# A change to a kernel

A Trainium2 kernel in raw Bass. Each change is traced through the code before it is run; then its result is given, and at the end why.

## The inputs

From the reference program:

~~~python
kernel_name = 'mk_prb_d1_jaxref_r4_40b166'
_drawn_inputs = setup_inputs
def setup_inputs(seed: int=0):
    np.random.seed(seed)
    _w = jnp.asarray
    def _L0_attn_setup():
        import jax, jax.numpy as jnp
        import numpy as np
        import math
        FACTOR = 1
        key = jax.random.key(seed)
        x = jax.random.normal(key, (8, 128, 1024), dtype=jnp.float32)
        return {'x': x}
    _L0_attn_in = _L0_attn_setup()
    def _L0_ffn_setup():
        import jax, jax.numpy as jnp
        import numpy as np
        _TRIPLES = [(1, 2, 3), (1, 4, 5), (1, 7, 6), (2, 4, 6), (2, 5, 7), (3, 4, 7), (3, 6, 5)]
        def _oct_struct():
            S = np.zeros((8, 8, 8), np.float32)
            S[0, 0, 0] = 1.0
            for i in range(1, 8):
                S[0, i, i] = 1.0
                S[i, 0, i] = 1.0
                S[i, i, 0] = -1.0
            for a, b, c in _TRIPLES:
                for x, y, z in ((a, b, c), (b, c, a), (c, a, b)):
                    S[x, y, z] = 1.0
                    S[y, x, z] = -1.0
            return jnp.asarray(S)
        S_OCT = _oct_struct()
        N_EMBD = 1024
        HIDDEN = 2732
        def ternary_dequant(W):
            scale = jnp.mean(jnp.abs(W))
            Wq = scale * jnp.clip(jnp.round(W / scale), -1.0, 1.0)
            return W + jax.lax.stop_gradient(Wq - W)
        def oct_ternary_linear(xp, W):
            Wq = ternary_dequant(W)
            M = jnp.einsum('jik,jod->koid', S_OCT, Wq)
            return jnp.einsum('...id,koid->...ko', xp, M)
        key = jax.random.key(seed)
        k1, k2, k3, k4 = jax.random.split(key, 4)
        B, T = (2, 512)
        d8, h8 = (N_EMBD // 8, HIDDEN // 8)
        std_in = 1.0 / np.sqrt(N_EMBD)
        std_h = 1.0 / np.sqrt(HIDDEN)
        return {'x': jax.random.normal(k1, (B, T, N_EMBD), jnp.float32), 'w_gate': jax.random.normal(k2, (8, h8, d8), jnp.float32) * std_in, 'w_up': jax.random.normal(k3, (8, h8, d8), jnp.float32) * std_in, 'w_down': jax.random.normal(k4, (8, d8, h8), jnp.float32) * std_h}
    _L0_ffn_in = _L0_ffn_setup()
    _d = {'L0_attn_x': _L0_attn_in['x'], 'L0_ffn_w_gate': _L0_ffn_in['w_gate'], 'L0_ffn_w_up': _L0_ffn_in['w_up'], 'L0_ffn_w_down': _L0_ffn_in['w_down']}
    _x0 = _d['L0_attn_x']
    _d['L0_attn_x'] = jax.random.normal(jax.random.fold_in(jax.random.key(seed), 1), (1, 2048, 1024), dtype=_x0.dtype)
    del _x0
    return _d
def setup_inputs(seed=0):
    import zlib
    import numpy as np
    out = dict(_drawn_inputs(seed))
    spreads = {}
    factors = {}
    for name, (base, spread) in spreads.items():
        noise = np.random.default_rng([zlib.crc32(name.encode()), seed]).standard_normal(out[name].shape)
        drawn = base * np.exp(spread * noise) if base else spread * noise
        out[name] = jnp.asarray(drawn.astype(out[name].dtype))
    for name, factor in factors.items():
        out[name] = (out[name] * factor).astype(out[name].dtype)
    return out
~~~

## The kernel

This version passes the check below. Parts that the changes do not touch are left out, as marked.

~~~python
def octonion_ffn_attention_kernel(nc, x, w_gate, w_up, w_down, dft, lag, out):
    import concourse.bass as bass
    from concourse import mybir
    from contextlib import ExitStack
    F32, F16, I32 = mybir.dt.float32, mybir.dt.float16, mybir.dt.int32
    ALU, ACT, AX = mybir.AluOpType, mybir.ActivationFunctionType, mybir.AxisListType
    P = 128
    ROWS, D = x.shape
    NJ, HB, DB = w_gate.shape
    NC = 3
    CH = -(-HB // NC)
    WIDE = tuple(len(range(c, HB, NC)) for c in range(NC))
    T = 256
    NT = T // P
    G = ROWS // T
    NTILE = ROWS // P
    N_W = NJ * HB * DB
    EPS = 1e-5
    XS = 512.0
    HS = 2.0 ** -7
    POWER = 1.0 / 4096.0
    MARGIN = 112.0
    LAG_SCALE = 16.0
    NL = lag.shape[2]
    NQ = dft.shape[1]
    TOP = 6
    STEPS = 35
    UP_SPECTRAL = (((0, 0, 10), (0, 11, 12), (1, 1, 13), (1, 10, 11), (2, 4, 8), (2, 15, 14), (3, 5, 15), (3, 14, 9)),
                   ((0, 6, 12), (0, 7, 8), (1, 12, 13), (1, 13, 9), (2, 2, 14), (2, 3, 10), (3, 8, 15), (3, 9, 11)))
    UP_TERMS = (((0, 18, 1), (0, 19, 5), (1, 20, 3), (1, 23, 6), (2, 16, 2), (2, 21, 4), (3, 17, 7), (3, 22, 0)),
                ((0, 19, 1), (0, 20, 6), (1, 18, 4), (1, 23, 2), (2, 21, 0), (2, 22, 5), (3, 16, 7), (3, 17, 3)))
    DOWN_SPECTRAL = (((0, 2, 9), (0, 9, 13), (1, 3, 12), (1, 8, 8), (2, 6, 11), (2, 13, 15), (3, 7, 14), (3, 12, 10)),
                     ((0, 0, 15), (0, 11, 8), (1, 1, 9), (1, 10, 14), (2, 4, 13), (2, 15, 10), (3, 5, 11), (3, 14, 12)))
    DOWN_TERMS = (((0, 20, 2), (0, 23, 7), (1, 16, 1), (1, 17, 5), (2, 18, 3), (2, 21, 4), (3, 19, 6), (3, 22, 0)),
                  ((0, 21, 2), (0, 24, 4), (1, 19, 0), (1, 20, 7), (2, 22, 5), (2, 23, 1), (3, 18, 6), (3, 25, 3)))
    UP_EIGHTS = ((16, 0, 1, 1), (17, 1, 3, -1), (20, 4, 2, 1), (22, 6, 2, -1))
    DOWN_EIGHTS = ((16, 0, 4, 1), (20, 4, 2, -1), (22, 6, 2, 1), (24, 0, 2, -1))
    NS, NSD = 24, 26
    units = [("T", 0, 0), ("S", 0), ("X", 0, 0), ("X", 0, 1), ("T", 1, 0), ("S", 1)]
    units += [("G", 0, 0, 0), ("G", 0, 0, 1), ("U", 0, 0, 0), ("U", 0, 0, 1), ("T", 0, 1), ("T", 1, 1), ("F", 0)]
    units += [("G", 0, 1, 0), ("U", 0, 1, 0), ("G", 0, 1, 1), ("U", 0, 1, 1), ("T", 0, 2), ("T", 1, 2)]
    units += [("X", 1, 0), ("S", 2), ("X", 1, 1)]
    units += [("G", 0, 2, 0), ("U", 0, 2, 0), ("G", 0, 2, 1), ("U", 0, 2, 1), ("F", 1), ("T", 2, 0), ("T", 2, 1), ("T", 2, 2)]
    for g in range(1, G):
        for c in range(NC):
            units += [("G", g, c, 0), ("U", g, c, 0), ("G", g, c, 1), ("U", g, c, 1)]
            if c < 2:
                units += [("N", g - 1, c)]
                if g < G - 1:
                    units += [("X", g + 1, c)]
            elif g < G - 1:
                units += [("F", g + 1)]
        if g == G - 1:
            units += [("R",)]
    units += [("-", i) for i in range(4)] + [("N", G - 1, 0), ("N", G - 1, 1)]
    N = len(units)
    place = {u: n for n, u in enumerate(units)}
    def rank(kinds):
        return {u: i for i, u in enumerate(u for u in units if u[0] in kinds)}
    prod_no = rank("GUN")
    quad_no = rank("GUNX")
    x_no, f_no, t_no, s_no = rank("X"), rank("F"), rank("T"), rank("S")
    g_no, u_no, n_no = rank("G"), rank("U"), rank("N")
    LAST = len(u_no) - 1
    halves, free_after = {}, {}
    spare = [(i, None) for i in range(8)]
    for u in units:
        if u[0] == "G" and u[3] == 0:
            two = sorted(spare[:2])
# ... lines 70 to 90 left out
    with ctx:
        def sb(name, shape, dt):
            return ctx.enter_context(nc.sbuf_tensor(name, shape, dt))
        def sem(name):
            return ctx.enter_context(nc.semaphore(name))
        wg = sb("wg", [P, NC, NS, P], F16)
        wu = sb("wu", [P, NC, NS, P], F16)
        wd = sb("wd", [CH, NSD, NC, DB], F16)
        xop = sb("xop", [P, 2, 2 * NJ, 2, T], F16)
        hop = sb("hop", [P, 8, 2 * NJ, 2, P], F16)
        hx = sb("hx", [P, 4, 4, T], F32)
# ... lines 102 to 145 left out
        slow_acc = slow[:, 6 * D:7 * D]
        slow_junk = slow[:, 7 * D:8 * D]
        slow_mask = slow[:, 8 * D:9 * D]
        slow_top = slow[:, 9 * D:9 * D + 8]
        slow_neg = slow[:, 9 * D + 8:9 * D + 9]
        slow_st = slow[:, 9 * D + 16:9 * D + 32]
        acc = ctx.enter_context(nc.psum_tensor("acc", [P, 4, 2, 512], F32))
        def bank_pair(n, rows=P):
            return acc[0:rows, n % 4, :, :]
        x_in = [sem(f"x_in{t}") for t in range(NT)]; zx_in = [sem(f"zx_in{t}") for t in range(NT)]
        w_in = [sem(f"w_in{m}") for m in range(3)]; tab_in = sem("tab_in"); out_st = sem("out_st")
        const_done = sem("const_done"); pchain = sem("pchain"); zeroed = sem("zeroed"); row_zero = sem("row_zero"); padded = sem("padded"); table_in = sem("table_in")
        abs_done = [sem(f"abs_done{m}") for m in range(3)]
        total_mm = sem("total_mm"); total_read = sem("total_read"); thr_done = [sem(f"thr_done{m}") for m in range(3)]
        wt_mm = sem("wt_mm"); sign_done = sem("sign_done"); tern_done = sem("tern_done"); pairs_done = sem("pairs_done")
        slots_done = sem("slots_done"); eights_done = sem("eights_done"); scales_done = sem("scales_done")
        x_mm = sem("x_mm"); spec_mm = sem("spec_mm"); term_mm = sem("term_mm"); dft_mm = sem("dft_mm"); lag_mm = sem("lag_mm"); flag_mm = sem("flag_mm")
        copied = sem("copied"); l1_done = sem("l1_done"); y_done = sem("y_done")
        xhi_done = sem("xhi_done"); xhs_done = sem("xhs_done"); xlo_done = sem("xlo_done"); x_ready = sem("x_ready"); fold_done = sem("fold_done")
        silu_done = sem("silu_done"); h_done = sem("h_done"); hhi_done = sem("hhi_done"); h_free = sem("h_free")
        hpair_done = sem("hpair_done"); hs_done = sem("hs_done"); hhs_done = sem("hhs_done"); h_ready = sem("h_ready")
        sum_done = sem("sum_done"); mean_done = sem("mean_done"); var_done = sem("var_done");
        newton = sem("newton"); ln_done = sem("ln_done"); norm_done = sem("norm_done"); dot_done = sem("dot_done")
        power_done = sem("power_done"); bound_done = sem("bound_done"); z_done = sem("z_done"); tail_pair = sem("tail_pair"); tail_sum = sem("tail_sum"); tail_ready = sem("tail_ready"); out_done = sem("out_done")
        chain = sem("chain"); flag_sum = sem("flag_sum"); flag_done = sem("flag_done"); dve_tick = sem("dve_tick")
        s_sem = {n: sem("slow_" + n) for n in ("x_in", "ex_in", "dve", "act", "st", "ob")}
        s_lag = sem("slow_lag"); s_add = sem("slow_add")
        x_rows = x.rearrange("(n p) d -> n p d", p=P)
        out_rows = out.rearrange("(n p) d -> n p d", p=P)
        block = ctx.enter_context(nc.Block())
        def half_of(c_halves, first, level):
            a, b = c_halves
            return hop[0:CH, a:b + 1:b - a, first:first + 4, level, :]
        def by_tile(a):
            return a.rearrange("p i (b t) -> p b i t", t=P)
        @block.sync
        def _(sp):
            for t in range(NT):
                sp.dma_start(xr[:, t, :], x_rows[t, :, :]).then_inc(x_in[t], 16)
            for lo, hi in ((0, 96), (96, 112), (112, 113)):
                if lo == 96:
                    sp.wait_ge(row_zero, 2)
                sp.dma_start(stage[1][lo:hi, :].rearrange("p (j e) -> p j e", j=NJ),
                             w_up[:, NC * lo:NC * hi, :].rearrange("j (p c) d -> p j (c d)", c=NC)).then_inc(w_in[1], 16)
            sp.dma_start(stage[1][113:114, :].rearrange("p (j e) -> p j e", j=NJ)[:, :, 0:2 * DB],
                         w_up[:, NC * 113:HB, :].rearrange("j (p c) d -> p j (c d)", c=2)).then_inc(w_in[1], 16)
            sp.dma_start(down_stage, w_down.rearrange("j o h -> o j h")).then_inc(w_in[2], 16)
            sp.dma_start(dft_sb[:, :, :], dft).then_inc(tab_in, 16)
            sp.dma_start(lag_sb[:, :, :], lag).then_inc(tab_in, 16)
            def load_x(g):
                sp.wait_ge(x_mm, x_no["X", g - 1, 1] + 1)
                sp.wait_ge(dot_done, NT * g)
                for t in range(NT):
                    sp.dma_start(xr[:, t, :], x_rows[NT * g + t, :, :]).then_inc(x_in[t], 16)
            load_x(1)
            load_x(2)
            sp.wait_ge(slots_done, len(t_no))
            sp.wait_ge(eights_done, len(t_no))
            for t in range(NT):
                sp.dma_start(zx[:, t, :], x_rows[t, :, :]).then_inc(zx_in[t], 16)
            for g in range(G):
                for t in range(NT):
                    k = NT * g + t
                    sp.wait_ge(out_done, k + 1)
                    sp.dma_start(out_rows[k, :, :], zx[:, t, :]).then_inc(out_st, 16)
                    if g < G - 1:
                        sp.wait_ge(out_st, 16 * (k + 1))
                        sp.dma_start(zx[:, t, :], x_rows[k + NT, :, :]).then_inc(zx_in[t], 16)
                    if t == 0 and g + 3 < G:
                        load_x(g + 3)
            sp.wait_ge(out_st, 16 * NTILE)
            sp.nop()
        @block.tensor
        def _(pe):
            pe.wait_ge(const_done, 2)
            def bank_free(u):
                kind = u[0]
                if kind == "G":
                    pe.wait_ge(silu_done, g_no[u] + 1)
# ... lines 225 to 228 left out
                elif kind == "X":
                    pe.wait_ge(x_ready, x_no[u] + 1)
                elif kind == "F":
                    pe.wait_ge(bound_done, f_no[u] + 1)
# ... lines 233 to 238 left out
            def gate_up(n, u, which):
# ... lines 240 to 242 left out
                if which == 0:
                    seen = set()
                    for i, (s, slot, form) in enumerate(UP_SPECTRAL[Y]):
                        for level in range(2):
                            last = nc.tensor.matmul(acc[:, n % 4, s // 2, T * (s % 2):T * (s % 2 + 1)], wm[:, c, slot, :],
                                                    xop[:, g % 2, form, level, :], start=s // 2 not in seen, stop=i % 4 == 3 and level == 1)
                            seen.add(s // 2)
                    last.then_inc(spec_mm, 1)
                else:
                    for i, (s, slot, form) in enumerate(UP_TERMS[Y]):
                        for level in range(2):
                            last = nc.tensor.matmul(acc[:, n % 4, s // 2, T * (s % 2):T * (s % 2 + 1)], wm[:, c, slot, :],
                                                    xop[:, g % 2, form, level, :], start=False, stop=i % 4 == 3 and level == 1, skip_group_check=True)
                    last.then_inc(term_mm, 1)
            def down(n, u, which):
# ... lines 258 to 273 left out
            for n in range(N + 2):
                if n < N:
                    u = units[n]
                    kind = u[0]
                    if n >= 4:
                        bank_free(units[n - 4])
                    if kind in "GU":
                        if u[3] == 0 and u[1] == 0:
# ... lines 282 to 301 left out
                    elif kind == "F":
                        if u[1] == 0:
                            pe.wait_ge(tab_in, 32)
                        pe.wait_ge(fold_done, u[1] + 1)
                        pe.wait_ge(xhs_done, x_no["X", u[1], 0] + 1)
                        for m in range(NQ):
                            for q in range(NQ):
                                fold = xop[:, u[1] % 2, 9, 0, :] if q == 0 else fold1[:, :]
                                last = nc.tensor.matmul(acc[:, n % 4, 0, T * m:T * (m + 1)], dft_sb[:, q, P * m:P * (m + 1)], fold,
                                                        start=m == 0 and q == 0, stop=m == NQ - 1 and q == NQ - 1)
                        last.then_inc(dft_mm, 1)
                    elif kind == "T":
                        _, m, c = u
                        if c == 0:
                            pe.wait_ge(w_in[m], 64 if m < 2 else 16)
                        for j in range(NJ):
                            if m < 2:
# ... lines 319 to 330 left out
                if n >= 2:
                    u = units[n - 2]
                    if u[0] in "GU":
                        pe.wait_ge(y_done, 4 * quad_no[u] + 4)
# ... lines 335 to 346 left out
        def _(act):
            for lo, hi in ((0, 96), (96, 112), (112, 113)):
                if lo == 96:
                    act.wait_ge(row_zero, 1)
                act.dma_start(stage[0][lo:hi, :].rearrange("p (j e) -> p j e", j=NJ),
                              w_gate[:, NC * lo:NC * hi, :].rearrange("j (p c) d -> p j (c d)", c=NC)).then_inc(w_in[0], 16)
            act.dma_start(stage[0][113:114, :].rearrange("p (j e) -> p j e", j=NJ)[:, :, 0:2 * DB],
                          w_gate[:, NC * 113:HB, :].rearrange("j (p c) d -> p j (c d)", c=2)).then_inc(w_in[0], 16)
            act.wait_ge(const_done, 2)
            nc.scalar.activation(junk[:, 0:1], ones[:, 0:1], ACT.Silu).then_inc(table_in, 1)
            act.wait_ge(table_in, 1)
            def row_sum(g, t):
                k = NT * g + t
                act.wait_ge(x_in[t], 16 * (g + 1))
                if k:
                    act.wait_ge(sum_done, k)
                if g:
                    act.wait_ge(var_done, NT * g)
                nc.scalar.activation(junk[:, :], xr[:, t, :], ACT.Copy, accum_out=sm[:, k:k + 1]).then_inc(sum_done, 1)
                if t == NT - 1:
                    act.wait_ge(sum_done, k + 1)
                    nc.scalar.activation(nm[:, NT * g:NT * g + NT], sm[:, NT * g:NT * g + NT], ACT.Copy, scale=-1.0 / D).then_inc(mean_done, 1)
            def row_var(g, t):
                k = NT * g + t
                act.wait_ge(mean_done, g + 1)
                act.wait_ge(sum_done, NT * g + NT)
                if k:
                    act.wait_ge(var_done, k)
                nc.scalar.activation(junk[:, :], xr[:, t, :], ACT.Square, bias=nm[:, k:k + 1], accum_out=vr[:, k:k + 1]).then_inc(var_done, 1)
            def normalise(g, t):
                k = NT * g + t
                act.wait_ge(ln_done, g + 1)
                nc.scalar.activation(xr[:, t, :], xr[:, t, :], ACT.Identity, bias=nmrs[:, k:k + 1], scale=rs[:, k:k + 1]).then_inc(norm_done, 1)
            def absolute(m):
                act.wait_ge(w_in[m], 64 if m < 2 else 16)
                act.wait_ge(zeroed, 1)
                whole = NJ * NC * DB
                if m == 0:
                    nc.scalar.activation(abs_junk[0:CH, whole // 2:whole], stage[0][0:CH, whole // 2:whole], ACT.Abs, accum_out=asum[0:CH, 0, 1:2]).then_inc(abs_done[0], 1)
                elif m == 1:
                    act.wait_ge(abs_done[0], 2)
                    nc.scalar.activation(abs_junk[0:CH, 0:whole], stage[1][0:CH, :], ACT.Abs, accum_out=asum[0:CH, 1, 0:1]).then_inc(abs_done[1], 1)
                else:
                    act.wait_ge(abs_done[1], 1)
                    nc.scalar.activation(abs_junk[:, 0:NJ * HB], stage[2], ACT.Abs, accum_out=asum[:, 2, 0:1]).then_inc(abs_done[2], 1)
            def signs(n, u):
                _, m, c = u
                k = t_no[u]
                rows, cols = (P, WIDE[c]) if m < 2 else (WIDE[c], DB)
                act.wait_ge(wt_mm, k + 1)
                act.wait_ge(thr_done[m], 1)
                if k >= 2:
                    act.wait_ge(pairs_done, k - 1)
                    act.wait_ge(eights_done, k - 1)
                for b in range(2):
                    nc.scalar.activation(wt[k % 2][0:rows, 4 * b:4 * b + 4, 0:cols],
                                         acc[0:rows, n % 4, b, :].rearrange("p (j d) -> p j d", j=4)[:, :, 0:cols],
                                         ACT.Sign, bias=thr[0:rows, m:m + 1]).then_inc(sign_done, 1)
            def eights(u):
                _, m, c = u
                k = t_no[u]
                act.wait_ge(tern_done, 2 * k + 2)
                for slot, j, count, sign in UP_EIGHTS if m < 2 else DOWN_EIGHTS:
                    if m < 2:
                        dst = (wg, wu)[m][:, c, slot:slot + count, 0:WIDE[c]]
                        src = wt[k % 2][:, j:j + count, 0:WIDE[c]]
                    else:
                        dst = wd[0:WIDE[c], slot:slot + count, c, :]
                        src = wt[k % 2][0:WIDE[c], j:j + count, :]
                    last = nc.scalar.activation(dst, src, ACT.Copy, scale=8.0 * sign)
                last.then_inc(eights_done, 1)
            for n in range(N + 8):
                if 3 <= n < N + 3 and units[n - 3][0] == "U":
                    u = units[n - 3]
                    _, g, c, Y = u
                    m = u_no[u]
# ... lines 423 to 425 left out
                    nc.scalar.activation(half_of(halves[g, c], 4 * Y, 0), by_tile(hx[0:CH, m % 4, :, :]), ACT.Copy).then_inc(hhi_done, 1)
                if n >= 6 and n - 6 < N and units[n - 6][0] == "U":
                    u = units[n - 6]
                    _, g, c, Y = u
                    m = u_no[u]
                    if m < LAST:
                        act.wait_ge(hs_done, 2 * m + 2)
                        sums = hs[:, 0:4, :]
                    else:
                        act.wait_ge(tail_sum, 1)
                        sums = pk[0:CH, :, :, :].rearrange("p a b t -> p (a b) t")
                    nc.scalar.activation(half_of(halves[g, c], NJ + 4 * Y, 0), by_tile(sums), ACT.Copy).then_inc(hhs_done, 1)
                if n < N:
                    u = units[n]
                    kind = u[0]
                    if u == ("T", 0, 0):
                        row_sum(0, 0)
                        row_sum(0, 1)
                        row_var(0, 0)
                        row_var(0, 1)
                        absolute(0)
                        normalise(0, 0)
                    if kind in "GUNX":
                        q = quad_no[u]
                        if q >= 2:
                            act.wait_ge(l1_done, 4 * q - 4)
                        pair = bank_pair(n)
                        if kind == "X":
                            act.wait_ge(x_mm, x_no[u] + 1)
                            nc.scalar.activation(pk[:, q % 2, :, :], pair[:, :, T:2 * T], ACT.Copy, scale=XS).then_inc(copied, 1)
                            nc.scalar.activation(xop[:, u[1] % 2, 4 * u[2]:4 * u[2] + 4, 0, :], pair.rearrange("p b (i t) -> p (b i) t", t=T),
                                                 ACT.Copy, scale=XS).then_inc(xhi_done, 1)
                        else:
                            act.wait_ge(spec_mm, prod_no[u] + 1)
                            if kind == "N":
                                nc.scalar.activation(pk[:, q % 2, :, :].rearrange("p y (i t) -> p y i t", t=P),
                                                     pair.rearrange("p y (s t) -> p y s t", t=P)[:, :, 1::2, :], ACT.Copy).then_inc(copied, 1)
                            else:
                                nc.scalar.activation(pk[0:CH, q % 2, :, :], pair[0:CH, :, T:2 * T], ACT.Copy).then_inc(copied, 1)
                    if kind == "F":
                        act.wait_ge(dft_mm, f_no[u] + 1)
                        nc.scalar.activation(pw[:, :, :].rearrange("p m t -> p (m t)"), acc[:, n % 4, 0, :], ACT.Square, scale=POWER).then_inc(power_done, 1)
                    if u == ("T", 1, 0):
                        absolute(1)
                    if u == ("G", 0, 0, 0):
                        absolute(2)
                if 2 <= n < N + 2 and units[n - 2][0] == "G":
                    u = units[n - 2]
                    m = g_no[u]
                    pair = bank_pair(n - 2, CH)
                    act.wait_ge(term_mm, prod_no[u] + 1)
                    if m >= 4:
                        act.wait_ge(h_free, m - 3)
                    if m == 0:
                        act.wait_ge(scales_done, 1)
                        act.wait_ge(abs_done[2], 1)
                    four = pair.rearrange("p b (i t) -> p (b i) t", t=T)
                    if u[3] == 0:
                        nc.scalar.activation(hx[0:CH, m % 4, 0:3, :], four[:, 0:3, :], ACT.Silu, scale=gsc[0:CH, :])
                        nc.scalar.activation(hx[0:CH, m % 4, 3, :], four[:, 3, :], ACT.Silu, scale=ngsc[0:CH, :]).then_inc(silu_done, 1)
                    else:
                        nc.scalar.activation(hx[0:CH, m % 4, :, :], four, ACT.Silu, scale=gsc[0:CH, :]).then_inc(silu_done, 1)
                if 1 <= n <= N:
                    u = units[n - 1]
                    if u[0] == "X":
                        act.wait_ge(y_done, 4 * quad_no[u] + 4)
                        nc.scalar.activation(xop[:, u[1] % 2, NJ + 4 * u[2]:NJ + 4 * u[2] + 4, 0, :],
                                             bank_pair(n - 1).rearrange("p b (i t) -> p (b i) t", t=T), ACT.Copy).then_inc(xhs_done, 1)
                    if u[0] == "T":
                        signs(n - 1, u)
                        eights(u)
                    if u[0] == "N":
                        _, g, t = u
                        k = NT * g + t
                        act.wait_ge(zx_in[t], 16 * (g + 1))
                        nc.scalar.activation(zx[:, t, :], zx[:, t, :], ACT.Identity, bias=nmrs[:, k:k + 1], scale=onep[:, k:k + 1]).then_inc(z_done, 1)
                if n in sum_at:
                    row_sum(*sum_at[n])
                if n in var_at:
                    row_var(*var_at[n])
                if n in norm_at:
                    normalise(*norm_at[n])
            act.wait_ge(flag_done, 1)
            rows_left = act.value_load(flag[0:1, 0:1])
            with act.If(rows_left > 0):
                act.wait_ge(out_st, 16 * NTILE)
                with act.Fori(0, NTILE) as n:
                    act.dma_start(slow_x[:, :], x[bass.ds(P * n, P), :]).then_inc(s_sem["x_in"], 16)
                    act.dma_start(slow_out[:, :], out[bass.ds(P * n, P), :]).then_inc(s_sem["x_in"], 16)
                    act.wait_ge(s_sem["ex_in"], n + 1)
                    nc.scalar.activation(slow_w[:, :], slow_corr[:, :], ACT.Exp, bias=slow_neg[:, :]).then_inc(s_sem["act"], 1)
                    act.wait_ge(s_sem["ob"], n + 1)
                    act.dma_start(out[bass.ds(P * n, P), :], slow_out[:, :]).then_inc(s_sem["st"], 16)
                    act.wait_ge(s_sem["st"], 16 * n + 16)
                    act.nop()
            act.nop()
        @block.vector
        def _(dve):
            count = [0]
            def link(ins):
                count[0] += 1
                ins.then_inc(chain, 1)
                dve.wait_ge(chain, count[0])
            nc.vector.memset(asum[:, :, :], 0.0).then_inc(zeroed, 1)
            for wm in (wg, wu):
                nc.vector.memset(wm[:, :, :, WIDE[2]:P], 0.0).then_inc(padded, 1)
            dve.wait_ge(padded, 2)
            dve.wait_ge(zeroed, 1)
            def thresholds(n, m):
                dve.wait_ge(total_mm, m + 1)
                nc.vector.tensor_reduce(tot[:, m:m + 1], acc[:, n % 4, 0, 0:2], AX.X, ALU.add).then_inc(total_read, 1)
                dve.wait_ge(total_read, m + 1)
                nc.vector.tensor_scalar_mul(thr[:, m:m + 1], tot[:, m:m + 1], 0.5 / N_W).then_inc(thr_done[m], 1)
                dve.wait_ge(thr_done[m], 1)
            def up_scales():
                nc.vector.tensor_scalar_mul(gsc[:, :], thr[:, 0:1], 0.5 / XS)
                nc.vector.tensor_scalar_mul(ngsc[:, :], thr[:, 0:1], -0.5 / XS)
                link(nc.vector.reciprocal(hsc[:, :], thr[:, 0:1]))
                link(nc.vector.tensor_scalar_mul(nhsc[:, :], hsc[:, :], -HS / (8.0 * XS)))
                nc.vector.tensor_scalar_mul(hsc[:, :], hsc[:, :], HS / (8.0 * XS)).then_inc(scales_done, 1)
                dve.wait_ge(scales_done, 1)
            def out_scales():
                link(nc.vector.tensor_scalar(osc[:, :], thr[:, 0:1], thr[:, 1:2], 2.0 / HS, ALU.mult, ALU.mult))
                link(nc.vector.tensor_tensor(osc[:, :], osc[:, :], thr[:, 2:3], ALU.mult))
                link(nc.vector.tensor_scalar_mul(nosc[:, :], osc[:, :], -1.0))
            def weight_slots(n, u):
# ... lines 552 to 565 left out
                nc.vector.tensor_tensor(s[:, 0:3:2, :, :], two[:, :, 0, :, :], two[:, :, 1, :, :], ALU.add)
                nc.vector.tensor_tensor(s[:, 1:4:2, :, :], two[:, :, 0, :, :], two[:, :, 1, :, :], ALU.subtract).then_inc(pairs_done, 1)
                dve.wait_ge(pairs_done, k + 1)
                for op, (a, alu) in enumerate(((0, ALU.add), (0, ALU.subtract), (1, ALU.add), (1, ALU.subtract))):
                    if m < 2:
                        dst = (wg, wu)[m][:, c, 4 * op:4 * op + 4, 0:cols].rearrange("p (b v) d -> p b v d", b=2)
# ... lines 572 to 575 left out
            def dot(g, t):
                k = NT * g + t
                dve.wait_ge(norm_done, NT * g + NT)
                if k:
                    dve.wait_ge(dot_done, k)
                nc.vector.scalar_tensor_tensor(dj[:, :], xr[:, t, 0:D // 2], 1.0, xr[:, t, D // 2:D], ALU.mult, ALU.mult,
                                               accum_out=dots[:, k:k + 1]).then_inc(dot_done, 1)
            def bound():
                dve.wait_ge(bound_done, G)
                dve.wait_ge(ln_done, G)
                dve.wait_ge(dot_done, NTILE)
                link(nc.vector.tensor_tensor(hb[:, :], rs[:, :], rs[:, :], ALU.mult))
                link(nc.vector.tensor_scalar(hb[:, :], hb[:, :], -LAG_SCALE * D * EPS, LAG_SCALE * D, ALU.mult, ALU.add))
                link(nc.vector.scalar_tensor_tensor(hb[:, :], dots[:, :], -2.0 * LAG_SCALE, hb[:, :], ALU.mult, ALU.add))
                link(nc.vector.tensor_tensor(hb[:, :], hb[:, :], dmin[:, :], ALU.min))
                link(nc.vector.tensor_scalar(hb[:, :], hb[:, :], MARGIN * LAG_SCALE, None, ALU.is_lt))
                nc.vector.tensor_reduce(fs[:, :], hb[:, :], AX.X, ALU.add).then_inc(flag_sum, 1)
            def quad_parts(n, u):
                kind, q = u[0], quad_no[u]
                pair = bank_pair(n, P if kind in "NX" else CH)
                rows = pair.shape[0]
                if kind == "N":
                    four = [pair[:, :, P * i:P * (i + 1)] for i in range(4)]
                    odd = [pk[:, q % 2, :, P * i:P * (i + 1)] for i in range(2)]
                    room = [bd[:, q % 2, :, P * i:P * (i + 1)] for i in range(2)]
                else:
                    four = [pair[:, i // 2, T * (i % 2):T * (i % 2 + 1)] for i in range(4)]
                    odd = [pk[0:rows, q % 2, i, :] for i in range(2)]
                    room = [bd[0:rows, q % 2, i, :] for i in range(2)]
                return four, odd, room
            def first_adds(n, u):
                kind, q = u[0], quad_no[u]
                (p0, p1, p2, _), (o1, o3), (b, d) = quad_parts(n, u)
                if kind == "X" and u[2] == 1:
                    b, d = d, b
                dve.wait_ge(copied, q + 1)
                if q >= 2:
                    dve.wait_ge(y_done, 4 * q - 4)
                if kind == "X":
                    nc.vector.scalar_tensor_tensor(b, p2, XS, o3, ALU.mult, ALU.add).then_inc(l1_done, 1)
                    dve.wait_ge(xlo_done, x_no[u] + 1)
                    nc.vector.scalar_tensor_tensor(p1, p0, XS, o1, ALU.mult, ALU.subtract).then_inc(l1_done, 1)
                    nc.vector.scalar_tensor_tensor(d, p2, XS, o3, ALU.mult, ALU.subtract).then_inc(l1_done, 1)
                    dve.wait_ge(l1_done, 4 * q + 2)
                    nc.vector.scalar_tensor_tensor(p0, p0, XS, o1, ALU.mult, ALU.add).then_inc(l1_done, 1)
                else:
                    nc.vector.tensor_tensor(b, p2, o3, ALU.add).then_inc(l1_done, 1)
                    nc.vector.tensor_tensor(p1, p0, o1, ALU.subtract).then_inc(l1_done, 1)
                    nc.vector.tensor_tensor(d, p2, o3, ALU.subtract).then_inc(l1_done, 1)
                    dve.wait_ge(l1_done, 4 * q + 2)
                    nc.vector.tensor_tensor(p0, p0, o1, ALU.add).then_inc(l1_done, 1)
            def second_adds(n, u):
                kind, q = u[0], quad_no[u]
                (p0, p1, p2, p3), _, (b, d) = quad_parts(n, u)
                dve.wait_ge(l1_done, 4 * q + 3)
                if kind == "X" and u[2] == 1:
                    if u[1] > 0:
                        dve.wait_ge(dft_mm, u[1])
                    nc.vector.tensor_tensor(fold1[:, :], p1, b, ALU.add).then_inc(fold_done, 1)
                if kind == "N":
                    nc.vector.tensor_tensor(p3, p1, d, ALU.subtract).then_inc(y_done, 1)
                    dve.wait_ge(l1_done, 4 * q + 4)
                    nc.vector.tensor_tensor(p2, p0, b, ALU.subtract).then_inc(y_done, 1)
                    dve.wait_ge(y_done, 4 * q + 1)
                    nc.vector.tensor_tensor(p1, p1, d, ALU.add).then_inc(y_done, 1)
                    dve.wait_ge(y_done, 4 * q + 2)
                    nc.vector.tensor_tensor(p0, p0, b, ALU.add).then_inc(y_done, 1)
                elif kind == "X":
                    nc.vector.scalar_tensor_tensor(p3, p1, -1.0, d, ALU.mult, ALU.add).then_inc(y_done, 1)
                    dve.wait_ge(l1_done, 4 * q + 4)
                    nc.vector.scalar_tensor_tensor(p2, p0, -1.0, b, ALU.mult, ALU.add).then_inc(y_done, 1)
                    dve.wait_ge(y_done, 4 * q + 1)
                    if u[2] == 1:
                        dve.wait_ge(fold_done, u[1] + 1)
                    nc.vector.tensor_tensor(p1, p1, d, ALU.add).then_inc(y_done, 1)
                    dve.wait_ge(y_done, 4 * q + 2)
                    nc.vector.tensor_tensor(p0, p0, b, ALU.add).then_inc(y_done, 1)
                elif u[3] == 0:
                    nc.vector.scalar_tensor_tensor(p3, p1, -1.0, d, ALU.mult, ALU.subtract).then_inc(y_done, 1)
                    dve.wait_ge(l1_done, 4 * q + 4)
                    nc.vector.scalar_tensor_tensor(p2, p0, -1.0, b, ALU.mult, ALU.subtract).then_inc(y_done, 1)
                    dve.wait_ge(y_done, 4 * q + 1)
                    nc.vector.scalar_tensor_tensor(p1, p1, -1.0, d, ALU.mult, ALU.add).then_inc(y_done, 1)
                    dve.wait_ge(y_done, 4 * q + 2)
                    nc.vector.scalar_tensor_tensor(p0, p0, -1.0, b, ALU.mult, ALU.add).then_inc(y_done, 1)
                else:
                    nc.vector.tensor_tensor(p3, p1, d, ALU.add).then_inc(y_done, 1)
                    dve.wait_ge(l1_done, 4 * q + 4)
                    nc.vector.tensor_tensor(p2, p0, b, ALU.add).then_inc(y_done, 1)
                    dve.wait_ge(y_done, 4 * q + 1)
                    nc.vector.tensor_tensor(p1, p1, d, ALU.subtract).then_inc(y_done, 1)
                    dve.wait_ge(y_done, 4 * q + 2)
                    nc.vector.tensor_tensor(p0, p0, b, ALU.subtract).then_inc(y_done, 1)
            def split_last(v):
                _, g, c, Y = v
                h = hx[0:CH, LAST % 4, :, :]
                four = bd[0:CH, :, :, :].rearrange("p a b t -> p (a b) t")
                sums = pk[0:CH, :, :, :].rearrange("p a b t -> p (a b) t")
                dve.wait_ge(h_done, LAST + 1)
                dve.wait_ge(y_done, 4 * quad_no[v] + 4)
                nc.vector.tensor_tensor(four[:, 0:3:2, :], h[:, 0:4:2, :], h[:, 1:4:2, :], ALU.add)
                nc.vector.tensor_tensor(four[:, 1:4:2, :], h[:, 0:4:2, :], h[:, 1:4:2, :], ALU.subtract).then_inc(tail_pair, 1)
                dve.wait_ge(tail_pair, 1)
                nc.vector.tensor_tensor(sums[:, 0:2, :], four[:, 0:2, :], four[:, 2:4, :], ALU.add)
                nc.vector.tensor_tensor(sums[:, 2:4, :], four[:, 0:2, :], four[:, 2:4, :], ALU.subtract).then_inc(tail_sum, 1)
                dve.wait_ge(hhi_done, LAST + 1)
                nc.vector.tensor_tensor(half_of(halves[g, c], 4 * Y, 1), by_tile(h), half_of(halves[g, c], 4 * Y, 0), ALU.subtract)
                dve.wait_ge(hhs_done, LAST + 1)
                dve.wait_ge(tail_sum, 1)
                nc.vector.tensor_tensor(half_of(halves[g, c], NJ + 4 * Y, 1), by_tile(sums), half_of(halves[g, c], NJ + 4 * Y, 0), ALU.subtract).then_inc(tail_ready, 1)
                dve.wait_ge(tail_ready, 1)
            for n in range(N + 2):
                u = units[n] if n < N else ("",)
                kind = u[0]
                if kind == "X":
                    four = bank_pair(n).rearrange("p b (i t) -> p (b i) t", t=T)
                    at = 4 * u[2]
                    dve.wait_ge(xhi_done, x_no[u] + 1)
                    nc.vector.scalar_tensor_tensor(xop[:, u[1] % 2, at:at + 4, 1, :], four, XS, xop[:, u[1] % 2, at:at + 4, 0, :], ALU.mult, ALU.subtract).then_inc(xlo_done, 1)
                if u == ("T", 0, 0):
                    dve.wait_ge(w_in[0], 64)
                    half = NJ * NC * DB // 2
                    nc.vector.tensor_reduce(asum[0:CH, 0, 0:1], stage[0][0:CH, 0:half], AX.X, ALU.add, apply_absolute_value=True).then_inc(abs_done[0], 1)
                    dve.wait_ge(ln_done, 1)
                    nc.vector.tensor_scalar(xr[:, 1, :], xr[:, 1, :], nm[:, 1:2], rs[:, 1:2], ALU.add, ALU.mult).then_inc(norm_done, 1)
                if kind and kind in "GUNX":
                    first_adds(n, u)
                if n >= 2:
                    v = units[n - 2]
                    if v[0] == "U":
                        m = u_no[v]
                        dve.wait_ge(term_mm, prod_no[v] + 1)
                        dve.wait_ge(silu_done, m + 1)
                        nc.vector.scalar_tensor_tensor(hx[0:CH, m % 4, :, :], hx[0:CH, m % 4, :, :], (hsc, nhsc)[v[3]][0:CH, :],
                                                       bank_pair(n - 2, CH).rearrange("p b (i t) -> p (b i) t", t=T), ALU.mult, ALU.mult).then_inc(h_done, 1)
                        if m == LAST:
                            split_last(v)
                    elif v[0] == "N":
                        _, g, t = v
                        pair = bank_pair(n - 2).rearrange("p y (i c) -> p y i c", c=DB)
                        res = zx[:, t, :].rearrange("p (i y c) -> p y i c", y=2, c=DB)
                        dve.wait_ge(term_mm, prod_no[v] + 1)
                        dve.wait_ge(z_done, n_no[v] + 1)
                        nc.vector.scalar_tensor_tensor(res[:, 0, :, :], pair[:, 0, :, :], osc[:, :], res[:, 0, :, :], ALU.mult, ALU.add)
                        nc.vector.scalar_tensor_tensor(res[:, 1, 0:3, :], pair[:, 1, 0:3, :], osc[:, :], res[:, 1, 0:3, :], ALU.mult, ALU.add)
                        nc.vector.scalar_tensor_tensor(res[:, 1, 3, :], pair[:, 1, 3, :], nosc[:, :], res[:, 1, 3, :], ALU.mult, ALU.add).then_inc(out_done, 1)
                    elif v[0] == "F":
                        dve.wait_ge(lag_mm, f_no[v] + 1)
                        nc.vector.tensor_reduce(dmin[:, NT * v[1]:NT * v[1] + NT], acc[:, (n - 2) % 4, 1, :].rearrange("p (t l) -> p t l", t=NT),
                                                AX.X, ALU.min).then_inc(bound_done, 1)
                if kind and kind in "GUNX":
                    second_adds(n, u)
                if kind == "S":
                    thresholds(n, u[1])
                    if u[1] == 0:
                        up_scales()
                    if u[1] == 2:
                        out_scales()
                if kind == "R":
                    dve.wait_ge(flag_mm, 1)
                    nc.vector.tensor_copy(flag[:, :], acc[:, n % 4, 0, 0:1]).then_inc(flag_done, 1)
                if 1 <= n <= N:
                    v = units[n - 1]
                    if v[0] == "X":
                        at = NJ + 4 * v[2]
                        dve.wait_ge(xhs_done, x_no[v] + 1)
                        nc.vector.tensor_tensor(xop[:, v[1] % 2, at:at + 4, 1, :], bank_pair(n - 1).rearrange("p b (i t) -> p (b i) t", t=T),
                                                xop[:, v[1] % 2, at:at + 4, 0, :], ALU.subtract).then_inc(x_ready, 1)
                    if v[0] == "T":
                        weight_slots(n - 1, v)
                if n in dot_at:
                    dot(*dot_at[n])
                if n == bound_at:
                    bound()
            dve.wait_ge(flag_done, 1)
            rows_left = dve.value_load(flag[0:1, 0:1])
            with dve.If(rows_left > 0):
                with dve.Fori(0, ROWS // P) as n:
                    step = [0]
                    def then(ins):
                        step[0] += 1
                        ins.then_inc(s_sem["dve"], 1)
                        dve.wait_ge(s_sem["dve"], STEPS * n + step[0])
                        dve.sem_inc(dve_tick, 1)
                    col = lambda i: slow_st[:, i:i + 1]
                    xx = slow_xx[:, 0:D]
                    dve.wait_ge(s_sem["x_in"], 32 * n + 32)
                    then(nc.vector.tensor_reduce(col(0), slow_x, AX.X, ALU.add))
                    then(nc.vector.tensor_scalar_mul(col(1), col(0), 1.0 / D))
                    then(nc.vector.tensor_scalar(slow_acc, slow_x, col(1), None, ALU.subtract))
                    then(nc.vector.scalar_tensor_tensor(slow_junk, slow_acc, 1.0, slow_acc, ALU.mult, ALU.mult, accum_out=col(2)))
                    then(nc.vector.tensor_scalar(col(3), col(2), 1.0 / D, EPS, ALU.mult, ALU.add))
                    then(nc.vector.tensor_scalar(col(5).bitcast(I32), col(3).bitcast(I32), 1, None, ALU.arith_shift_right))
                    then(nc.vector.tensor_copy(col(6), col(5).bitcast(I32)))
# ... lines 770 to 805 left out
        def _(pool):
            for m in range(2):
                nc.gpsimd.memset(up_stage[m][96:CH, :, 2, :], 0.0).then_inc(row_zero, 1)
                pool.wait_ge(row_zero, m + 1)
            nc.gpsimd.memset(ident[:, :], 0.0).then_inc(pchain, 1)
            nc.gpsimd.memset(ones[:, :], 1.0).then_inc(const_done, 1)
            pool.wait_ge(pchain, 1)
            nc.gpsimd.affine_select(out=ident[:, :], in_=ident[:, :], compare_op=ALU.not_equal, fill=1.0, base=0,
                                    pattern=[[-1, P]], channel_multiplier=1).then_inc(const_done, 1)
            nc.gpsimd.memset(mh[:, :], -0.5).then_inc(pchain, 1)
            pool.wait_ge(pchain, 2)
            def rstd(g):
                two = slice(NT * g, NT * g + NT)
                pool.wait_ge(var_done, NT * g + NT)
                if g:
                    pool.wait_ge(ln_done, g)
                nc.gpsimd.tensor_scalar(vr[:, two], vr[:, two], 1.0 / D, EPS, ALU.mult, ALU.add).then_inc(newton, 1)
                pool.wait_ge(newton, 6 * g + 1)
                nc.gpsimd.tensor_tensor(r0[:, :], vr[:, two], mh[:, :], ALU.pow).then_inc(newton, 1)
                pool.wait_ge(newton, 6 * g + 2)
                nc.gpsimd.tensor_tensor(rr[:, :], r0[:, :], r0[:, :], ALU.mult).then_inc(newton, 1)
                pool.wait_ge(newton, 6 * g + 3)
                nc.gpsimd.tensor_tensor(rr[:, :], rr[:, :], vr[:, two], ALU.mult).then_inc(newton, 1)
                pool.wait_ge(newton, 6 * g + 4)
                nc.gpsimd.tensor_scalar(rr[:, :], rr[:, :], -0.5, 1.5, ALU.mult, ALU.add).then_inc(newton, 1)
                pool.wait_ge(newton, 6 * g + 5)
                nc.gpsimd.tensor_tensor(rs[:, two], r0[:, :], rr[:, :], ALU.mult).then_inc(newton, 1)
                pool.wait_ge(newton, 6 * g + 6)
                nc.gpsimd.tensor_tensor(nmrs[:, two], nm[:, two], rs[:, two], ALU.mult)
                nc.gpsimd.tensor_scalar_add(onep[:, two], rs[:, two], 1.0).then_inc(ln_done, 1)
            rstd(0)
            for u, m in u_no.items():
                if m == LAST:
                    break
                _, g, c, Y = u
                if m in rstd_at:
                    rstd(rstd_at[m])
                h = hx[0:CH, m % 4, :, :]
                pool.wait_ge(h_done, m + 1)
                if m:
                    pool.wait_ge(hs_done, 2 * m)
                nc.gpsimd.tensor_tensor(hs[:, 4:8:2, :], h[:, 0:4:2, :], h[:, 1:4:2, :], ALU.add)
                nc.gpsimd.tensor_tensor(hs[:, 5:8:2, :], h[:, 0:4:2, :], h[:, 1:4:2, :], ALU.subtract).then_inc(hpair_done, 1)
                pool.wait_ge(hpair_done, m + 1)
                if m:
                    pool.wait_ge(h_ready, m)
                nc.gpsimd.tensor_tensor(hs[:, 0:2, :], hs[:, 4:6, :], hs[:, 6:8, :], ALU.add).then_inc(hs_done, 1)
                nc.gpsimd.tensor_tensor(hs[:, 2:4, :], hs[:, 4:6, :], hs[:, 6:8, :], ALU.subtract).then_inc(hs_done, 1)
                pool.wait_ge(hhi_done, m + 1)
                nc.gpsimd.tensor_tensor(half_of(halves[g, c], 4 * Y, 1), by_tile(h), half_of(halves[g, c], 4 * Y, 0), ALU.subtract).then_inc(h_free, 1)
                pool.wait_ge(hhs_done, m + 1)
                pool.wait_ge(hs_done, 2 * m + 2)
                nc.gpsimd.tensor_tensor(half_of(halves[g, c], NJ + 4 * Y, 1), by_tile(hs[:, 0:4, :]), half_of(halves[g, c], NJ + 4 * Y, 0), ALU.subtract).then_inc(h_ready, 1)
def kernel(L0_attn_x, L0_ffn_w_gate, L0_ffn_w_up, L0_ffn_w_down):
    import numpy as _np
# ... lines 861 to 863 left out
    L, P = 1024, 128
# ... lines 865 to 882 left out
    args = [nc.dram_tensor(n, a.shape, _mybir.dt.from_np(a.dtype), kind="ExternalInput").ap() for n, a in arrays.items()]
    out = nc.dram_tensor("out_y", (2048, L), _mybir.dt.float32, kind="ExternalOutput").ap()
# ... lines 885 to 888 left out
~~~

## The check

Each version is built for the chip and then run in the instruction-level simulator with its race detector on. The run must end, and the outputs must be finite and agree with the reference within bounds. A version can fail by a data race, a semaphore race, a deadlock, NaN or inf, wrong values, a read of memory that it has not written, or a refusal by the build. The simulator fills memory that was never written with NaN and refuses most reads of bytes that still belong to an earlier tile.

## Change 1, to the kernel above

~~~diff
--- before.py
+++ after.py
@@ -182,6 +182,7 @@
         def _(sp):
             for t in range(NT):
                 sp.dma_start(xr[:, t, :], x_rows[t, :, :]).then_inc(x_in[t], 16)
+            sp.wait_ge(w_in[0], 64)
             for lo, hi in ((0, 96), (96, 112), (112, 113)):
                 if lo == 96:
                     sp.wait_ge(row_zero, 2)
@@ -462,6 +463,8 @@
                                                      pair.rearrange("p y (s t) -> p y s t", t=P)[:, :, 1::2, :], ACT.Copy).then_inc(copied, 1)
                             else:
                                 nc.scalar.activation(pk[0:CH, q % 2, :, :], pair[0:CH, :, T:2 * T], ACT.Copy).then_inc(copied, 1)
+                    if u == ("X", 0, 1):
+                        eights(units[0])
                     if kind == "F":
                         act.wait_ge(dft_mm, f_no[u] + 1)
                         nc.scalar.activation(pw[:, :, :].rearrange("p m t -> p (m t)"), acc[:, n % 4, 0, :], ACT.Square, scale=POWER).then_inc(power_done, 1)
@@ -493,7 +496,8 @@
                                              bank_pair(n - 1).rearrange("p b (i t) -> p (b i) t", t=T), ACT.Copy).then_inc(xhs_done, 1)
                     if u[0] == "T":
                         signs(n - 1, u)
-                        eights(u)
+                        if n > 1:
+                            eights(u)
                     if u[0] == "N":
                         _, g, t = u
                         k = NT * g + t
@@ -613,6 +617,10 @@
                     dve.wait_ge(y_done, 4 * q - 4)
                 if kind == "X":
                     nc.vector.scalar_tensor_tensor(b, p2, XS, o3, ALU.mult, ALU.add).then_inc(l1_done, 1)
+                    four = bank_pair(n).rearrange("p b (i t) -> p (b i) t", t=T)
+                    at = 4 * u[2]
+                    dve.wait_ge(xhi_done, x_no[u] + 1)
+                    nc.vector.scalar_tensor_tensor(xop[:, u[1] % 2, at:at + 4, 1, :], four, XS, xop[:, u[1] % 2, at:at + 4, 0, :], ALU.mult, ALU.subtract).then_inc(xlo_done, 1)
                     dve.wait_ge(xlo_done, x_no[u] + 1)
                     nc.vector.scalar_tensor_tensor(p1, p0, XS, o1, ALU.mult, ALU.subtract).then_inc(l1_done, 1)
                     nc.vector.scalar_tensor_tensor(d, p2, XS, o3, ALU.mult, ALU.subtract).then_inc(l1_done, 1)
@@ -687,11 +695,6 @@
             for n in range(N + 2):
                 u = units[n] if n < N else ("",)
                 kind = u[0]
-                if kind == "X":
-                    four = bank_pair(n).rearrange("p b (i t) -> p (b i) t", t=T)
-                    at = 4 * u[2]
-                    dve.wait_ge(xhi_done, x_no[u] + 1)
-                    nc.vector.scalar_tensor_tensor(xop[:, u[1] % 2, at:at + 4, 1, :], four, XS, xop[:, u[1] % 2, at:at + 4, 0, :], ALU.mult, ALU.subtract).then_inc(xlo_done, 1)
                 if u == ("T", 0, 0):
                     dve.wait_ge(w_in[0], 64)
                     half = NJ * NC * DB // 2
@@ -727,7 +730,7 @@
                     second_adds(n, u)
                 if kind == "S":
                     thresholds(n, u[1])
-                    if u[1] == 0:
+                    if u[1] == 1:
                         up_scales()
                     if u[1] == 2:
                         out_scales()
~~~

### Trace

1. The diff, hunk by hunk.
 - Sync queue: `sp.wait_ge(w_in[0], 64)` goes before the `stage[1]` loads.
 - Scalar loop: `eights(units[0])` is added at unit ("X",0,1). It touches `wt[0]`, `wg` and `eights_done`.
 - Scalar loop: `if n > 1` removes that call from trip n=1.
 - `first_adds`: the low-part instruction (pair of PSUM banks, `xop` level 1, `xlo_done`) is inserted after the `b` add.
 - Vector loop: the same instruction and its `xhi_done` wait leave the top of the trip.
 - `up_scales()` moves from ("S",0) to ("S",1): `gsc`, `ngsc`, `hsc`, `nhsc`, `chain`, `scales_done`.

2. Can the sync wait hang? The Scalar queue issues four `w_gate` DMAs, each `.then_inc(w_in[0], 16)`, so the total is 64. They need only `row_zero` >= 1 from Pool. The two `xr` loads precede the new wait, and nothing in those four DMAs needs `w_in[1]`. The wait is met, and it only delays `w_up`, `w_down` and the tables.

3. Moved `eights`. Units 0 to 6 are T00, S0, X00, X01, T10, S1, G000. Trip n=1 runs `signs(0, ...)` only; trip n=3 runs `eights(units[0])` with k=0, waiting `tern_done` >= 2. Vector makes those in `weight_slots` at its n=1, before any X work, although part of that function is left out. T10 has k=1 and uses `wt[1]`. T01 (n=12) has k=2, reuses `wt[0]`, and waits `eights_done` >= 1, already issued at n=3. Order stays k=0, then k=1 at n=5, so the counts keep their meaning. The total remains nine, which `sp.wait_ge(eights_done, len(t_no))` wants. The gate products' own waits are left out.

4. Moved `up_scales`. ("S",1) is unit 5. It reads `thr[:, 0:1]`, written at n=1 and covered by `dve.wait_ge(thr_done[m], 1)` there. The `chain` counts come from `count[0]` in issue order, so they still match. First reader of `gsc`: Scalar at n=8 for G000, behind `act.wait_ge(scales_done, 1)`. First reader of `hsc`: Vector at n=10 for U000, after its own `scales_done` wait at n=5. No reader precedes the writer.

5. Low part, values. Are the raw transforms intact at its new place? Before it only `b = p2*XS + o3` runs, and `b` lies in `bd`, in SBUF. The writes of `p1` and `p0` into PSUM come after `dve.wait_ge(xlo_done, x_no[u] + 1)`. So all four raw quarters are read, and `xop` level 0 is behind `xhi_done`. `four` and `at` are defined locally, from `bank_pair(n)` and `u[2]`; later uses in the outer loop define their own. The values are right.

6. Low part, progress. Scalar issues `copied` and then `xhi_done` for the same unit with no wait between. Vector's chain `copied`, `b`, `xhi_done` is therefore met. For X00, q=0, so no `l1_done` wait applies; later units require only quads up to q-2. No cycle.

7. What went with the removed block? Its `dve.wait_ge(xhi_done, x_no[u] + 1)` stood before `first_adds`, so it also held back the `b` add. Now the waits before `b` are `copied` >= q+1 and, for q >= 2, `y_done`. On Scalar the sequence is: copy `pair[:, :, T:2 * T]` with `copied`, then the activation over `pair.rearrange(...)`, all of both banks, with `xhi_done`.

8. First trip, X00, n=2: banks `acc[:, 2, 0, :]` and `acc[:, 2, 1, :]`. Once `copied` reaches 1, Scalar starts reading all 1024 columns on 128 partitions. Vector, released by the same increment, reads `p2`, which is `acc[:, 2, 1, 0:256]`, on 128 partitions. Is there another order? `xhi_done` is awaited only after `b`, and Scalar does not wait on `l1_done` between the two activations. Nothing orders the pair. Both are reads, so no value depends on it by address. The Trainium skill's PSUM page, however, says any two of these engines on one bank and quadrant at once collide, ScalarE read against VectorE read included, with wrong data for readers.

9. Middle and last X trips, such as X(1,0) and those for the last group: an older `y_done` bound does not name the current `xhi_done`. The same gap recurs. For G, U and N, Scalar makes no second read of the pair after `copied` until later semaphores, so only X is exposed.

10. Weighing. Waits, scales and `eights` close. The remaining fault is the unordered Scalar and Vector reads of the second bank of each X pair, met first at X00. A detector that counts only conflicts with a write would let it through; the forecast is a PSUM bank conflict.

Verdict before the run: it fails with a data race (chance of passing: 37 in 100).

### Result

The version failed with a data race.

~~~text
PsumBankConflict: PSUM bank conflict (core 0): DVE READ(acc) and the earlier Activation READ(acc) both use PSUM bank 5, partitions 0-31, and nothing orders them: the earlier instruction is Activation instruction #16 and engine DVE is only synchronized with Activation instructions through #15.
Prior Instruction I-6987 : ACT Activation out=[dt.float16@xop_set:[[16384, 128], [512, 4], [1, 256]]] in=[dt.float32@acc_set+2048:[[4096, 128], [1, 1024]], 0, 512, 0] func=ActivationFunctionType.Copy  update:S[xhi_done]++1
Current Instruction I-8219 : DVE TensorScalarPtr wait:S[copied]>=1 out=[dt.float32@bd_set:[[1024, 128], [1, 256]]] in=[dt.float32@acc_set+2560:[[4096, 128], [1, 256]], 512, dt.float32@pk_set+256:[[1024, 128], [1, 256]]] op0=AluOpType.mult reverse0=False op1=AluOpType.add reverse1=False apply_transpose=False is_tensor_scalar_addr=False is_scalar_tensor_tensor=True is_tensor_tensor_scan=False negate_second_output=False  update:S[l1_done]++1
~~~

## Trying a fix

Step 8 found this. I-6987 is the Scalar activation that increments `xhi_done`; I-8219 is the `b` add for X00, waiting only `copied` >= 1. They meet in PSUM bank 5. The `xhi_done` wait must come before the `b` add, which covers every X unit.

~~~diff
--- before.py
+++ after.py
@@ -617,8 +617,8 @@
                     dve.wait_ge(y_done, 4 * q - 4)
                 if kind == "X":
+                    dve.wait_ge(xhi_done, x_no[u] + 1)
                     nc.vector.scalar_tensor_tensor(b, p2, XS, o3, ALU.mult, ALU.add).then_inc(l1_done, 1)
                     four = bank_pair(n).rearrange("p b (i t) -> p (b i) t", t=T)
                     at = 4 * u[2]
-                    dve.wait_ge(xhi_done, x_no[u] + 1)
                     nc.vector.scalar_tensor_tensor(xop[:, u[1] % 2, at:at + 4, 1, :], four, XS, xop[:, u[1] % 2, at:at + 4, 0, :], ALU.mult, ALU.subtract).then_inc(xlo_done, 1)
                     dve.wait_ge(xlo_done, x_no[u] + 1)
~~~

With the wait ahead of `b`, both Scalar reads of the X pair finish before Vector touches it, and the low part stays after `b`. No count changes. Scalar issues `xhi_done` right after `copied` without needing `b`, so no cycle appears. The moved `eights` and `up_scales` keep their producers and readers in order on the printed lines. The remaining risk is a left-out wait in the tensor queue or `weight_slots`; a pass is likely. Chance of passing: 90 in 100.

The patched version passed the check.

The patched version passed, though not on a chip. It cures the fault: the `b` add now follows both Scalar reads of the pair. It gives up only the overlap of that add with Scalar's second read, which was the fault itself; the low part stays after `b`. One line serves every X unit, and no other printed place needs it. The left-out lines of the tensor queue and `weight_slots` cannot be judged from the printed text; only the run speaks for them.

## Why change 1 failed

The rule comes from the message and agrees with the Trainium skill's PSUM page: two engines on one bank and quadrant at once collide, two reads included. In the passing kernel the `xhi_done` wait at the top of the trip stood ahead of `first_adds` and so protected the `b` line as well. By that page a chip would be harmed if the reads overlap: the collision raises an error and colliding readers mostly get wrong data.

The trace in hindsight. The forecast was right, and by the reported cause. Steps 7 and 8 decided it.

One false detail: step 3 has "T01 (n=12)". Counted from `units`, ("T",0,1) is unit 10, and its `signs` run at n=11; unit 12 is ("F",0). The conclusion holds, since `eights(units[0])` is issued at n=3.

The result settles step 10's doubt: the checker does count a read against a read. The patched version keeps the sync wait, the moved `eights`, the moved `up_scales` and the low part after `b`, so together they pass the check; no run tested them one by one. Step 3 rested in part on left-out lines of `weight_slots`.

To carry over. When a block moves later on one engine, list the waits that move with it, and check whether instructions now ahead of them touch a PSUM bank and quadrant that another engine may still be using, reads against reads included.
